# A change to a kernel

A Trainium2 kernel in raw Bass. Each change is traced through the code before it is run; then its result is given, and at the end why.

## The inputs

From the reference program:

~~~python
kernel_name = 'mk_macaron_d2_jaxref_r8_6a3c23'
~~~

The reference program's inputs, by name, type and shape:

~~~text
L0_attn_hidden_states: float32 [1, 1024, 512]
L0_attn_Wq: float32 [512, 4096]
L0_attn_bq: float32 [4096]
L0_attn_Wk: float32 [512, 4096]
L0_attn_bk: float32 [4096]
L0_attn_Wv: float32 [512, 4096]
L0_attn_bv: float32 [4096]
L0_attn_Wo: float32 [4096, 512]
L0_attn_bo: float32 [512]
L0_attn_gq: float32 [4096]
L0_attn_gk: float32 [4096]
L0_ffn_w12: float32 [1024, 512]
L0_ffn_b12: float32 [1024]
L0_ffn_w3: float32 [512, 512]
L0_ffn_b3: float32 [512]
L1_attn_Wq: float32 [4096, 512]
L1_attn_bq: float32 [4096]
L1_attn_Wk: float32 [1024, 512]
L1_attn_bk: float32 [1024]
L1_attn_Wv: float32 [1024, 512]
L1_attn_bv: float32 [1024]
L1_attn_Wo: float32 [512, 4096]
L1_attn_M: float32 [8, 128, 128]
L1_attn_z: float32 [8, 128]
L1_ffn_w_gate: float32 [1376, 512]
L1_ffn_w_up: float32 [1376, 512]
L1_ffn_w_down: float32 [512, 1376]
~~~

## The kernel

This version passes the check below. Parts that the changes do not touch are left out, as marked.

~~~python
from contextlib import ExitStack
import concourse.bass as bass
from concourse import mybir
F32 = mybir.dt.float32
F32R = mybir.dt.float32r
ALU = mybir.AluOpType
ACT = mybir.ActivationFunctionType
AX = mybir.AxisListType
P = 128
TOK = 1024
DM = 512
NT = TOK // P
KB = DM // P
HALF = 512
NH = TOK // HALF
# ... lines 16 to 32 left out
KVH = 8
REP = HEADS // KVH
# ... lines 35 to 108 left out
class Prefetch:
# ... lines 110 to 132 left out
    def high(self, act):
        act.wait_ge(self.s_in, 16)
        self.nc.scalar.activation(self.first.hi[:, :self.n], self.first.raw[:, :self.n], ACT.Copy)\
            .then_inc(self.s_hi, 1)
    def low(self, eng, engine):
        eng.wait_ge(self.s_hi, 1)
        engine.tensor_tensor(self.first.lo[:, :self.n], self.first.raw[:, :self.n],
                                     self.first.hi[:, :self.n], ALU.subtract).then_inc(self.s_lo, 1)
# ... lines 141 to 148 left out
class ValuePrefetch:
# ... lines 150 to 155 left out
    def high(self, act):
        act.wait_ge(self.s_in, 16)
        self.nc.scalar.activation(self.weights.hi[:], self.weights.raw[:], ACT.Copy).then_inc(self.s_hi, 1)
    def low(self, eng, engine):
        eng.wait_ge(self.s_hi, 1)
        engine.tensor_tensor(self.weights.lo[:], self.weights.raw[:], self.weights.hi[:], ALU.subtract)\
# ... lines 162 to 175 left out
class LayerNorm:
# ... lines 177 to 205 left out
    def normalise(self, v, k):
        nc = self.nc
        t = k - 2
        if 0 <= t < NT:
            v.wait_ge(self.s_rstd, t + 1)
            wait(v, self.s_T, t - 1)
            nc.vector.tensor_scalar(self.xn[:, t % 2, :], self.core.x[:, t, :], self.meanvar[:, t, 0:1],
                                    self.rstd[:, t:t + 1], ALU.subtract, ALU.mult).then_inc(self.s_xn, 1)
        for t in [k - 3] if k < NT else {NT + 1: [NT - 3], NT + 2: [NT - 2, NT - 1]}.get(k, []):
            if t >= 0:
                v.wait_ge(self.s_hi, t + 1)
                nc.vector.tensor_tensor(self.lo[:, :, t * P:(t + 1) * P], self._psum(t),
                                        self.hi[:, :, t * P:(t + 1) * P], ALU.subtract).then_inc(self.s_lo, 1)
# ... lines 219 to 221 left out
    def variance(self, pool, k):
        nc = self.nc
        if k < NT:
            pool.wait_ge(self.s_aggr, k + 1)
            nc.gpsimd.tensor_scalar(self.var[:, k:k + 1], self.meanvar[:, k, 1:2], LN_EPS, None, ALU.add)\
                .then_inc(self.s_var, 1)
    def newton(self, pool, k):
        nc = self.nc
        t = k - 1
        if 0 <= t < NT:
# ... lines 232 to 238 left out
            nc.gpsimd.tensor_scalar(self.corr[:, c], self.corr[:, c], -0.5, 1.5, ALU.mult, ALU.add)\
# ... lines 240 to 243 left out
    def scalar(self, act, k):
        self.high(act, k)
        self.root(act, k)
        if self.keep is not None:
            for t in [k - 4] if k < self.STEPS - 1 else [NT - 2, NT - 1]:
                if t >= 0:
                    act.wait_ge(self.s_lo, t + 1)
                    for i, part in enumerate(self.keep):
                        last = self.nc.scalar.activation(part[:, :, t * P:(t + 1) * P],
                                                         self._psum(t)[:, 2 * i:2 * i + 2, :], ACT.Copy)
                    last.then_inc(self.s_kept, 1)
    def high(self, act, k):
        t = k - 3
        if 0 <= t < NT:
            act.wait_ge(self.s_T, t + 1)
            self.nc.scalar.activation(self.hi[:, :, t * P:(t + 1) * P], self._psum(t), ACT.Copy)\
# ... lines 260 to 310 left out
def setup_block(core, ins, following, ahead):
    nc, ln = core.nc, core.ln
    SIZE = NT // NH
    with ExitStack() as ctx:
# ... lines 315 to 342 left out
        def _(v):
# ... lines 344 to 348 left out
            def variances(i):
                c = batch(i)
                v.wait_ge(s_aggr, SIZE * (i + 1))
                nc.vector.tensor_scalar(ln.var[:, c], ln.meanvar[:, c, 1], LN_EPS, None, ALU.add).then_inc(s_var, 1)
            def roots(i):
# ... lines 354 to 362 left out
                nc.vector.scalar_tensor_tensor(out=ln.rstd[:, c], in0=ln.corr[:, c], scalar=1.5, in1=ln.r0[:, c],
                                               op0=ALU.add, op1=ALU.mult).then_inc(s_rstd, 1)
            def normalise(t):
                v.wait_ge(s_rstd, t // SIZE + 1)
                wait(v, s_T, t - 1)
                nc.vector.tensor_scalar(ln.xn[:, t % 2, :], core.x[:, t, :], ln.meanvar[:, t, 0:1],
                                        ln.rstd[:, t:t + 1], ALU.subtract, ALU.mult).then_inc(s_xn, 1)
            def low(t):
                v.wait_ge(s_hi, t + 1)
                nc.vector.tensor_tensor(ln.lo[:, :, t * P:(t + 1) * P], psum(t), ln.hi[:, :, t * P:(t + 1) * P],
                                        ALU.subtract).then_inc(s_lo, 1)
# ... lines 374 to 399 left out
        def _(act):
# ... lines 401 to 404 left out
            def high(t):
                act.wait_ge(s_T, t + 1)
                nc.scalar.activation(ln.hi[:, :, t * P:(t + 1) * P], psum(t), ACT.Copy).then_inc(s_hi, 1)
# ... lines 408 to 434 left out
def ffn0_block(core, ins, tag, following, ahead, weights=None):
    nc = core.nc
    x, xT = core.x, core.ln
    with ExitStack() as ctx:
# ... lines 439 to 461 left out
        units = [(mb, th) for mb in range(MB0) for th in range(NH)]
        def tok(th):
            return slice(th * HALF, (th + 1) * HALF)
# ... lines 465 to 487 left out
        def _(pool):
# ... lines 489 to 491 left out
            for u, (mb, th) in enumerate(units):
                nc.gpsimd.tensor_tensor(x[:, u, :], x[:, u, :], b3[:], ALU.add).then_inc(biased, 1)
                pool.wait_ge(h_hi_done, u + 1)
                nc.gpsimd.tensor_tensor(h_lo[:, mb, tok(th)], h[:, u % 2, :], h_hi[:, mb, tok(th)], ALU.subtract)\
                    .then_inc(h_lo_done, 1)
                if th == 0:
                    pool.wait_ge(w3_hi_done, mb + 1)
                    nc.gpsimd.tensor_tensor(w3_lo[:, mb, :], w3[:, mb, :], w3_hi[:, mb, :], ALU.subtract)\
# ... lines 500 to 503 left out
        def _(v):
            for u, (mb, th) in enumerate(units):
                x1, x2 = core.bank(2 * (u % 2)), core.bank(2 * (u % 2) + 1)
                if th == 0 and mb + 1 < MB0:
                    v.wait_ge(w_hi_done, mb + 1)
                    nxt = w[(mb + 1) % 2]
                    nc.vector.tensor_tensor(nxt.lo[:], nxt.raw[:], nxt.hi[:], ALU.subtract).then_inc(w_lo_done, 1)
# ... lines 511 to 515 left out
                nc.vector.scalar_tensor_tensor(out=gated[:, u % 2, :], in0=x1, scalar=b12[:, mb:mb + 1],
                                               in1=sig[:, u % 2, :], op0=ALU.add, op1=ALU.mult)\
# ... lines 518 to 520 left out
                nc.vector.scalar_tensor_tensor(out=h[:, u % 2, :], in0=x2, scalar=b12[:, MB0 + mb:MB0 + mb + 1],
                                               in1=gated[:, u % 2, :], op0=ALU.add, op1=ALU.mult)\
                    .then_inc(h_done, 1)
            for k in range(ln.STEPS):
                ln.vector_first(v, k)
                if k < NT:
                    v.wait_ge(down_done, k + 1)
                    v.wait_ge(biased, k + 2)
                    nc.vector.scalar_tensor_tensor(out=x[:, k, :], in0=core.bank(4 + k % 2), scalar=0.5,
                                                   in1=x[:, k, :], op0=ALU.mult, op1=ALU.add).then_inc(added, 1)
# ... lines 531 to 533 left out
        def _(act):
            def w_split(b):
# ... lines 536 to 538 left out
                nc.scalar.activation(w[b % 2].hi[:], w[b % 2].raw[:], ACT.Copy).then_inc(w_hi_done, 1)
            def split(u):
                mb, th = units[u]
                act.wait_ge(h_done, u + 1)
                nc.scalar.activation(h_hi[:, mb, tok(th)], h[:, u % 2, :], ACT.Copy).then_inc(h_hi_done, 1)
            for u, (mb, th) in enumerate(units):
                if th == 0 and mb + 1 < MB0:
# ... lines 546 to 554 left out
                if th == 0:
                    act.wait_ge(w3_in, 16)
                    nc.scalar.activation(w3_hi[:, mb, :], w3[:, mb, :], ACT.Copy).then_inc(w3_hi_done, 1)
# ... lines 558 to 563 left out
        def _(pe):
            for u, (mb, th) in list(enumerate(units))[1:]:
                wait(pe, w_lo_done, mb)
                wait(pe, h_done, u - 1)
                for part in range(2):
                    last = product(nc, core.bank(2 * (u % 2) + part), [
                        (w[mb % 2].parts((part * KB + k) * P), (xT.hi[:, k, tok(th)], xT.lo[:, k, tok(th)]))
# ... lines 571 to 588 left out
def qkv_block(core, ins, scratch, values):
    nc = core.nc
    with ExitStack() as ctx:
# ... lines 592 to 595 left out
        QUADS, UNITS, EARLY, WITHIN, BODY = 4, 8, 5, 1, 6
# ... lines 597 to 658 left out
        def tail_units(g):
            return range(EARLY, BODY) if is_first(g) else range(UNITS if is_last(g) else BODY)
        def head(j, kind):
# ... lines 662 to 691 left out
        def _(sp):
# ... lines 693 to 696 left out
            def store(g, j, kind):
                n = nth(g, j) * 4 + kind + 1
                def there(name):
                    return scratch[name][bass.ds(g * GROUP + head(j, kind), 1), :,
# ... lines 701 to 710 left out
            def store_values(g, u):
                dst = scratch["v"][bass.ds(g * GROUP, GROUP), :, u, :].rearrange("h p d -> p h d")
                sp.wait_ge(v_res_done, g * UNITS + u + 1)
                sp.dma_start(dst, v_res[u % 2][:].rearrange("p (h d) -> p h d", h=GROUP))\
                    .then_inc(core.tail_stored if is_last(g) and u >= UNITS - 2 else v_stored[u % 2], 16)
# ... lines 716 to 719 left out
            def body(g):
                for j in range(QUADS):
                    if j >= 2 and not is_last(g) or j < 2 and not is_first(g):
                        load(g + j // 2, (j + 2) % QUADS)
                    if j == 0 and not is_first(g):
                        for u in range(BODY, UNITS):
                            store_values(g - 1, u)
                        src = ins["bv"][bass.ds(g * HALF, HALF)].partition_broadcast(P)
                        sp.wait_ge(v_res_done, g * UNITS)
# ... lines 729 to 766 left out
        def _(pool):
            def sums_of_weights(g, j, fourth):
# ... lines 769 to 771 left out
                if fourth:
                    wait(pool, late_lo, c)
                    pool.wait_ge(s_made, c * 4 + 3)
                    nc.gpsimd.tensor_tensor(s[3], a12, s[1], ALU.subtract).then_inc(s_made, 1)
# ... lines 776 to 778 left out
                nc.gpsimd.tensor_tensor(s[0], a21, a22, ALU.add).then_inc(s_made, 1)
                nc.gpsimd.tensor_tensor(s[2], a11, a21, ALU.subtract).then_inc(s_made, 1)
                pool.wait_ge(s_made, c * 4 + 1)
                nc.gpsimd.tensor_tensor(s[1], s[0], a11, ALU.subtract).then_inc(s_made, 1)
            def add_square(g, j, kind):
# ... lines 784 to 787 left out
                nc.gpsimd.tensor_tensor(part, part, sq[square(0, j, kind) % 4], ALU.add).then_inc(acc_done, 1)
            def add_output_bias(t):
                pool.wait_ge(bo_in, 16)
                nc.gpsimd.tensor_tensor(core.x[:, t, :], core.x[:, t, :], bo, ALU.add).then_inc(bo_added, 1)
# ... lines 792 to 822 left out
        def _(act):
            def high_blocks(g, j):
# ... lines 825 to 827 left out
                nc.scalar.activation(o[:, 0:2 * PART].rearrange("p (k c) -> p k c", k=KB), w[:, :, 0, :], ACT.Copy)\
                    .then_inc(early_hi, 1)
            def high_sums(g, j):
                c, o = g * QUADS + j, left_hi[j % 2]
                act.wait_ge(s_made, c * 4 + 3)
                nc.scalar.activation(o[:, S1 * PART:(S3 + 1) * PART].rearrange("p (s n) -> p s n", s=3),
                                     s_raw[:, 0:3, :], ACT.Copy).then_inc(early_hi, 1)
            def high_late(g, j):
                c, w, o = g * QUADS + j, weights(g, j), left_hi[j % 2]
                wait(act, p3_done, c - 1)
                nc.scalar.activation(o[:, A22 * PART:(A22 + 1) * PART].rearrange("p (k c) -> p k c", k=2),
                                     w[:, 2:4, 1, :], ACT.Copy).then_inc(late_hi, 1)
                act.wait_ge(s_made, c * 4 + 4)
                nc.scalar.activation(o[:, S4 * PART:(S4 + 1) * PART], s_raw[:, 3, :], ACT.Copy)\
                    .then_inc(late_hi, 1)
            def shared(g, j, kind):
                n, m = nth(g, j), square(g, j, kind)
                act.wait_ge(c_done[kind], g * QUADS + j + 1)
                if is_query(j):
                    wait(act, q_stored[kind], n * 32)
                    nc.scalar.activation(q_hi[kind][:], res[kind][:], ACT.Copy,
                                         scale=gain_now[:, head(j, kind):head(j, kind) + 1]).then_inc(q_hi_done, 1)
                wait(act, acc_done, m - 1)
                nc.scalar.activation(sq[square(0, j, kind) % 4], res[kind][:], ACT.Square).then_inc(sq_done, 1)
            def bias(j, kind):
                return bias_now[j % 2][:, head(j, kind):head(j, kind) + 1]
# ... lines 854 to 868 left out
            def split_values(g, k):
                act.wait_ge(v_in, g * 16)
                wait(act, v_done, g * UNITS)
                nc.scalar.activation(values.hi[:, k, :], values.raw[:, k, :], ACT.Copy).then_inc(v_hi_done, 1)
            def high_right(k, h, n):
                b = (slice(None), slice(k, k + 2), slice(h * HALF, (h + 1) * HALF))
                act.wait_ge(t_made, n)
                nc.scalar.activation(t_hi[b], of_raw(k, h), ACT.Copy).then_inc(t_hi_done, 1)
# ... lines 877 to 925 left out
            nc.scalar.activation(core.first.hi[:], core.kn, ACT.Copy).then_inc(k0_hi_done, 1)
# ... lines 927 to 933 left out
        def _(v):
            def low(g, j, done, n, a, b, src, k):
                hi, lo = left_hi[j % 2], left_lo[j % 2]
                v.wait_ge(done, (g * QUADS + j) * 2 + n)
                return nc.vector.tensor_tensor(lo[:, a * PART:b * PART].rearrange("p (k n) -> p k n", k=k), src,
                                               hi[:, a * PART:b * PART].rearrange("p (k n) -> p k n", k=k),
                                               ALU.subtract)
# ... lines 941 to 951 left out
            def q_low(g, j, kind):
                if is_query(j):
                    v.wait_ge(q_hi_done, nth(g, j) * 4 + kind + 1)
                    nc.vector.scalar_tensor_tensor(out=q_lo[kind][:], in0=res[kind][:],
                                                   scalar=gain_now[:, head(j, kind):head(j, kind) + 1],
                                                   in1=q_hi[kind][:], op0=ALU.mult, op1=ALU.subtract)\
                        .then_inc(q_lo_done, 1)
            def evict(g, j, kind, bank, kept):
                res_free(v, g, j, kind)
                nc.vector.tensor_tensor(res[kind][:], bank, kept, ALU.add).then_inc(c_done[kind], 1)
# ... lines 962 to 976 left out
            def keep_u2(g, j):
# ... lines 978 to 980 left out
                nc.vector.tensor_scalar(u2[j % 2], e_bank(j), bias_now[j % 2][:, head(j, C12):head(j, C12) + 1], None,
                                        ALU.add).then_inc(u2_kept, 1)
            def split_values(g, k):
                v.wait_ge(v_hi_done, g * KB - KB + k + 1)
                nc.vector.tensor_tensor(values.lo[:, k, :], values.raw[:, k, :], values.hi[:, k, :], ALU.subtract)\
                    .then_inc(v_lo_done, 1)
            def evict_values(g, u):
                if not is_first(g) or u >= FIRST:
                    v.wait_ge(v_done, g * UNITS + u + 1)
                v.wait_ge(bv_in, g * 16 + 16)
                wait(v, v_stored[u % 2], (g * 4 + u // 2) * 16)
                nc.vector.tensor_tensor(v_res[u % 2][:], values_bank(g, u), bv[:], ALU.add).then_inc(v_res_done, 1)
            def factors():
                v.wait_ge(sums_done, 1)
                nc.vector.tensor_scalar(ms, SUMS_BANK[:, 0:2 * NT].rearrange("p (a t) -> p a t", a=2),
                                        1.0 / INNER, RMS_EPS, ALU.mult, ALU.add).then_inc(ms_done, 1)
# ... lines 997 to 1003 left out
                nc.vector.tensor_scalar(corr, corr, -0.5, 1.5, ALU.mult, ALU.add).then_inc(rs_done, 1)
# ... lines 1005 to 1012 left out
            def first_key():
# ... lines 1014 to 1020 left out
                nc.vector.tensor_tensor(core.first.lo[:], core.kn, core.first.hi[:], ALU.subtract)\
# ... lines 1022 to 1031 left out
            def low_right(k, h, n):
                b = (slice(None), slice(k, k + 2), slice(h * HALF, (h + 1) * HALF))
                v.wait_ge(t_hi_done, n)
                nc.vector.tensor_tensor(t_lo[b], of_raw(k, h), t_hi[b], ALU.subtract).then_inc(t_lo_done, 1)
            nc.vector.tensor_tensor(f[0][0], f[0][1], f[0][0], ALU.subtract).then_inc(t_made, 1)
# ... lines 1037 to 1039 left out
            nc.vector.tensor_tensor(f[0][1], f[1][1], f[0][1], ALU.subtract).then_inc(t_made, 1)
# ... lines 1041 to 1044 left out
            nc.vector.tensor_tensor(f[1][1], f[1][1], f[0][0], ALU.subtract).then_inc(t_made, 1)
# ... lines 1046 to 1050 left out
            def body(g):
                for j in range(QUADS):
# ... lines 1053 to 1062 left out
                    if j == 0 and is_first(g):
                        v.wait_ge(t_made, 3)
                        nc.vector.tensor_tensor(f[1][0], f[1][0], f[1][1], ALU.subtract).then_inc(t_made, 1)
# ... lines 1066 to 1100 left out
                for u in units[1:]:
# ... lines 1102 to 1106 left out
                    if is_last(g) and u == UNITS - 2:
# ... lines 1108 to 1110 left out
        def _(pe):
# ... lines 1112 to 1136 left out
            def values_unit(g, u):
# ... lines 1138 to 1140 left out
                if not is_first(g) or u >= EARLY:
                    wait(pe, v_res_done, g * UNITS + u - (1 if u < 2 else 2))
# ... lines 1143 to 1162 left out
            def spread():
                pe.wait_ge(diag_done, 1)
                for th in range(NH):
                    last = nc.tensor.matmul(core.bank(th), ones[:], diag[:, 4 * th:4 * th + 4, :],
# ... lines 1167 to 1170 left out
            def body(g):
# ... lines 1172 to 1202 left out
                for u in tail_units(g):
# ... lines 1204 to 1211 left out
                    if is_last(g) and u == UNITS - 2:
                        first_scores()
            groups(pe, body)
def attention_block(core, ins, scratch, following, ahead):
# ... lines 1216 to 1219 left out
    BODY = 2 * NT
    STEPS = HEADS * NT
    with ExitStack() as ctx:
# ... lines 1223 to 1285 left out
        def _(sp):
            def load(dst, src, h, arrived):
                sp.dma_start(dst, src[bass.ds(h, 1)].rearrange("a p n -> p (a n)")).then_inc(arrived, 16)
            def head(h, hp):
# ... lines 1290 to 1301 left out
            head(0, 0)
            sp.wait_ge(core.tail_stored, 2 * 16)
            head(1, 1)
            with sp.Fori(1, HEADS // 2) as i:
                for hp in range(2):
                    head(2 * i + hp, hp)
            prefetch.load(sp)
        @block.gpsimd
        def _(pool):
            def part_lo(dst, a, b, done, count, arrived):
                pool.wait_ge(arrived, count)
                nc.gpsimd.tensor_tensor(dst, a, b, ALU.subtract).then_inc(done, 1)
# ... lines 1314 to 1342 left out
        def _(act):
            def k_split(h, hp):
                wait(act, kn_done, h)
                wait(act, s_scores, (h - 1) * NT)
                nc.scalar.activation(k2[hp][0], kn[:], ACT.Copy).then_inc(k_hi, 1)
            def v_part(h, hp):
                act.wait_ge(v_in, (h + 1) * 16)
                wait(act, s_pv, 2 * h - 2)
                nc.scalar.activation(v2[hp][0], v_raw[:], ACT.Copy).then_inc(v_hi, 1)
            def step(i, l):
                p = BODY * i + l
                if l % 4 == OUT_LAG % 4 and exists(i, l, OUT_LAG):
# ... lines 1355 to 1357 left out
                    nc.scalar.activation(y2[jp][0][:], core.bank(PV_BANK), ACT.Copy).then_inc(s_y_hi, 1)
                if exists(i, l, T_LAG):
                    q = p - T_LAG
                    J, jp, _, w = lagging(i, l, T_LAG)
                    for b in range(2):
# ... lines 1363 to 1365 left out
                        nc.scalar.activation(
                            pT2[jp][0][:, 4 * b:4 * b + 4, w * P:(w + 1) * P],
                            T_BANKS[:, b * HALF:(b + 1) * HALF].rearrange("p (k n) -> p k n", k=4),
                            ACT.Copy).then_inc(s_pT_hi, 1)
# ... lines 1370 to 1383 left out
                if l % NT == 5 and exists(i, l):
# ... lines 1385 to 1387 left out
                    nc.scalar.activation(o2[par][0][:], o_raw[:], ACT.Copy).then_inc(o_hi, 1)
# ... lines 1389 to 1396 left out
        def _(v):
            def step(i, l):
                p = BODY * i + l
                if l % 4 == OUT_LAG % 4 and exists(i, l, OUT_LAG):
                    J, jp, _, _ = lagging(i, l, OUT_LAG)
                    v.wait_ge(s_y_hi, J + 1)
                    nc.vector.tensor_tensor(y2[jp][1][:], core.bank(PV_BANK), y2[jp][0][:], ALU.subtract)\
# ... lines 1404 to 1411 left out
                if exists(i, l, T_LAG):
                    q = p - T_LAG
                    _, jp, _, w = lagging(i, l, T_LAG)
                    for b in range(2):
                        v.wait_ge(s_pT_hi, 2 * q + b + 1)
                        out = (slice(None), slice(4 * b, 4 * b + 4), slice(w * P, (w + 1) * P))
                        nc.vector.tensor_tensor(
                            pT2[jp][1][out], T_BANKS[:, b * HALF:(b + 1) * HALF].rearrange("p (k n) -> p k n", k=4),
                            pT2[jp][0][out], ALU.subtract).then_inc(s_pT_lo, 1)
# ... lines 1421 to 1424 left out
                if exists(i, l, WO_LAG):
# ... lines 1426 to 1432 left out
                    nc.vector.scalar_tensor_tensor(out=x[:, tile, :], in0=core.bank(WO_BANK), scalar=rsums[:, c:c + 1],
                                                   in1=x[:, tile, :], op0=ALU.mult, op1=ALU.add)\
# ... lines 1435 to 1505 left out
class Truncation:
# ... lines 1507 to 1528 left out
    def nearest(self, v, n):
# ... lines 1530 to 1532 left out
        self.nc.vector.tensor_scalar(self.near[:, s, :], self.mag[:, s, :], ROUND, ROUND, ALU.add, ALU.subtract)\
# ... lines 1534 to 1537 left out
    def lower(self, engine, eng, n):
        s = n % 2
        eng.wait_ge(self.s_over, n + 1)
        engine.tensor_tensor(self.near[:, s, :], self.near[:, s, :], self.over[:, s, :], ALU.subtract)\
# ... lines 1542 to 1547 left out
def ffn1_block(core, ins, tag, following=None, ahead=None, out=None):
    nc = core.nc
    x, xT = core.x, core.ln
    with ExitStack() as ctx:
# ... lines 1552 to 1596 left out
        def _(pool):
            for b in range(IB):
                pool.wait_ge(wd_hi_done, b + 1)
                nc.gpsimd.tensor_tensor(wd_lo[:, b, :], wd[b % 2][:], wd_hi[:, b, :], ALU.subtract)\
                    .then_inc(wd_lo_done, 1)
                for th in range(NH):
                    tr.lower(nc.gpsimd, pool, NH * b + th)
                    tr.signed(nc.gpsimd, pool, NH * b + th, inter[:, b, th * HALF:(th + 1) * HALF])
# ... lines 1605 to 1617 left out
        def _(act):
            def w_split(b):
                wait(act, w_in[b % 2], 16 * (b // 2))
                wait(act, up_done, NH * (b - 1) - 1)
                nc.scalar.activation(w[b % 2].hi[:], w[b % 2].raw[:], ACT.Copy).then_inc(w_hi_done, 1)
            for n in range(UP_UNITS + 1):
                if n < UP_UNITS:
                    b, th = n // NH, n % NH
                    if th == 0:
# ... lines 1627 to 1629 left out
                        nc.scalar.activation(wd_hi[:, b, :], wd[b % 2][:], ACT.Copy).then_inc(wd_hi_done, 1)
# ... lines 1631 to 1646 left out
        def _(v):
            def w_split(b):
                v.wait_ge(w_hi_done, b)
                nc.vector.tensor_tensor(w[b % 2].lo[:], w[b % 2].raw[:], w[b % 2].hi[:], ALU.subtract)\
                    .then_inc(w_lo_done, 1)
            for n in range(UP_UNITS + 1):
                if n < UP_UNITS:
                    b, th = n // NH, n % NH
                    if th == 0 and b + 1 < IB:
# ... lines 1656 to 1668 left out
            def add(t):
                v.wait_ge(tr.s_out, UP_UNITS + t + 1)
                nc.vector.scalar_tensor_tensor(out=x[:, t, :], in0=q8[:, t % 2, :], scalar=0.5, in1=x[:, t, :],
                                               op0=ALU.mult, op1=ALU.add).then_inc(added, 1)
            for k in range(NT + AFTER):
# ... lines 1674 to 1683 left out
                if k - LN_LAG in range(NT):
                    add(k - LN_LAG)
# ... lines 1686 to 1692 left out
        def _(pe):
            for n in range(1, UP_UNITS):
                b, th = n // NH, n % NH
                s = slice(th * HALF, (th + 1) * HALF)
# ... lines 1697 to 1719 left out
def retrieval_block(core, ins, following, ahead):
    nc = core.nc
    x, xT = core.x, core.ln
    with ExitStack() as ctx:
# ... lines 1724 to 1733 left out
        WO_RING = 3
        wo = [sb(f"wo{i}", [P, 2, DM]) for i in range(WO_RING)]
        wo_hi, wo_lo = sb("wo_hi", [P, KVH, DM], F32R), sb("wo_lo", [P, KVH, DM], F32R)
# ... lines 1737 to 1739 left out
        ret_hi, ret_lo = sb("ret_hi", [P, KVH, TOK], F32R), sb("ret_lo", [P, KVH, TOK], F32R)
        bq = core.ln.spare[:, 0:KVH]
        den = rden = core.ln.spare[:, KVH:KVH + 2 * TH].rearrange("p (m t) -> p m t", m=2)
        w.append(Chunk(nc, ctx, "rt_w2", HEADW, raw=raws[0], pad=whole(HEADW)))
        w_in = [sem(f"w_in{i}") for i in range(2)]
        bq_in, wo_in = sem("bq_in"), [sem(f"wo_in{i}") for i in range(WO_RING)]
        w_hi_done, w_lo_done = sem("w_hi_done"), sem("w_lo_done")
        wo_pairs, wo_summed, wo_hi_done, wo_lo_done = (
            sem(n) for n in ("wo_pairs", "wo_summed", "wo_hi_done", "wo_lo_done"))
        q_done, neg_done, er_done, sig_done, sig_hi_done, sig_lo_done = (
            sem(n) for n in ("q_done", "neg_done", "er_done", "sig_done", "sig_hi_done", "sig_lo_done"))
        nd_done, den_done, rden_done, ret_done, ret_T, ret_hi_done, ret_lo_done = (
            sem(n) for n in ("nd_done", "den_done", "rden_done", "ret_done", "ret_transposed", "ret_hi_done",
                             "ret_lo_done"))
        y_done, added = sem("y_done"), sem("added")
        block = core.open_block(ctx)
        UNITS = KVH * NH
        LAG = 2
        def tok(n):
            return slice(n % NH * HALF, (n % NH + 1) * HALF)
        def wo_sum(h):
            return wo[(2 * h + 1) % WO_RING][:, 0, :]
        def nd_bank(m, pair):
            return core.bank(2 + 2 * (m % 2) + pair).rearrange("p (t n) -> p t n", t=2)
        @block.sync
        def _(sp):
            sp.dma_start(bq, ins["bq1T"]).then_inc(bq_in, 16)
            for h in range(KVH):
                for p in (2 * h, 2 * h + 1):
                    wait(sp, wo_lo_done if (p - WO_RING) % 2 else wo_summed, (p - WO_RING) // 2 + 1)
                    sp.dma_start(wo[p % WO_RING][:], ins["wo1T"][h, p % 2 * 2:p % 2 * 2 + 2]
                                 .rearrange("g e n -> e g n")).then_inc(wo_in[p % WO_RING], 16)
                if h + 2 < KVH:
                    wait(sp, w_lo_done, h)
                    sp.dma_start(raws[h % 2][:, :HEADW], ins["heads"][h + 2]).then_inc(w_in[h % 2], 16)
            sp.wait_ge(nd_done, NH * (KVH - 1))
            sp.wait_ge(w_lo_done, KVH - 1)
            prefetch.load(sp)
        @block.gpsimd
        def _(pool):
            def w_low(h):
                i, raw = h % RING, raws[h % 2]
                pool.wait_ge(w_hi_done, h)
                nc.gpsimd.tensor_tensor(w[i].lo[:, :HEADW], raw[:, :HEADW], w[i].hi[:, :HEADW], ALU.subtract)\
                    .then_inc(w_lo_done, 1)
            w_low(1)
            for n in range(UNITS):
                h, th = n // NH, n % NH
                pool.wait_ge(sig_hi_done, n + 1)
                nc.gpsimd.tensor_tensor(sig_lo[:, n % 2, :], sig[:, n % 2, :], sig_hi[:, n % 2, :], ALU.subtract)\
                    .then_inc(sig_lo_done, 1)
                two = wo[n % WO_RING]
                pool.wait_ge(wo_in[n % WO_RING], 16 * (n // WO_RING + 1))
                nc.gpsimd.tensor_tensor(two[:, 0, :], two[:, 0, :], two[:, 1, :], ALU.add).then_inc(wo_pairs, 1)
                if th == 1 and h + 2 < KVH:
                    w_low(h + 2)
            prefetch.low(pool, nc.gpsimd)
            for k in range(ln.STEPS):
                ln.gpsimd(pool, k)
        @block.scalar
        def _(act):
            def w_split(h):
                wait(act, w_in[h % 2], 16 * (h // 2))
                wait(act, nd_done, NH * (h + 1 - RING))
                nc.scalar.activation(w[h % RING].hi[:, :HEADW], raws[h % 2][:, :HEADW], ACT.Copy)\
                    .then_inc(w_hi_done, 1)
            w_split(1)
            act.wait_ge(bq_in, 16)
            for n in range(UNITS + LAG + 1):
                if n < UNITS:
                    h, th = n // NH, n % NH
                    act.wait_ge(neg_done, n + 1)
                    nc.scalar.activation(sig[:, n % 2, :], sig[:, n % 2, :], ACT.Exp)
                    wait(act, sig_done, n - 1)
                    nc.scalar.activation(r[:, n % 2, :], core.bank(n % 2), ACT.Relu, bias=bq[:, h:h + 1])\
                        .then_inc(er_done, 1)
                m = n - LAG - 1
                if m >= 0:
                    act.wait_ge(ret_T, m + 1)
                    nc.scalar.activation(ret_hi[:, m // NH, tok(m)], core.bank(6 + m % 2), ACT.Copy)\
                        .then_inc(ret_hi_done, 1)
                if n < UNITS:
# ... lines 1822 to 1830 stand in the diff
            for k in range(ln.STEPS):
# ... lines 1832 to 1837 stand in the diff
                if n < UNITS:
                    wait(v, q_done, n)
                    wait(v, sig_lo_done, n - 1)
# ... lines 1841 to 1846 stand in the diff
                        nc.vector.tensor_scalar_add(den[:, m % 2, 2 * pair:2 * pair + 2], nd_bank(m, pair)[:, :, HD],
                                                    RET_EPS).then_inc(den_done, 1)
                    v.wait_ge(den_done, 2 * m + 2)
                    nc.vector.reciprocal(rden[:, m % 2, :], den[:, m % 2, :]).then_inc(rden_done, 1)
                    v.wait_ge(rden_done, m + 1)
                    wait(v, ret_T, m - 1)
                    for pair in range(2):
                        two = slice(2 * pair, 2 * pair + 2)
                        nc.vector.tensor_tensor(ret[:, m % 2, two, :], nd_bank(m, pair)[:, :, 0:HD],
                                                rden[:, m % 2, two].unsqueeze(2).broadcast_to([P, 2, HD]), ALU.mult)\
                            .then_inc(ret_done, 1)
                if n < UNITS:
# ... lines 1859 to 1877 stand in the diff
                    v.wait_ge(y_done, k + 1)
                    nc.vector.tensor_tensor(x[:, k, :], core.bank(k % 2), x[:, k, :], ALU.add)\
                        .then_inc(added, 1)
                    v.wait_ge(added, k + 1)
                ln.vector(v, k)
        @block.tensor
        def _(pe):
            def project(t, heads):
                s = slice(t * P, (t + 1) * P)
                return product(nc, core.bank(t % 2), [
                    ((ret_hi[:, h, s], ret_lo[:, h, s]), (wo_hi[:, h, :], wo_lo[:, h, :])) for h in heads],
                    start=heads[0] == 0, stop=heads[-1] == KVH - 1)
            def num_den(m):
                pe.wait_ge(sig_lo_done, m + 1)
                wait(pe, ret_done, 2 * (m - 1))
                for t in range(TH):
                    s = slice(t * P, (t + 1) * P)
                    last = product(nc, nd_bank(m, t // 2)[:, t % 2, 0:MZ], [
                        ((sig_hi[:, m % 2, s], sig_lo[:, m % 2, s]), w[m // NH % RING].parts(KB * HD, MZ))])
                last.then_inc(nd_done, 1)
            def back(m):
                pe.wait_ge(ret_done, 2 * m + 2)
                wait(pe, ret_lo_done, m - 1)
                for t in range(TH):
                    last = nc.tensor.transpose(core.bank(6 + m % 2)[:, t * P:(t + 1) * P], ret[:, m % 2, t, :],
                                               core.ident[:])
                last.then_inc(ret_T, 1)
            for n in range(UNITS):
                wait(pe, w_lo_done, n // NH)
                wait(pe, er_done, n - 1)
                if n == 0:
                    continue
                product(nc, core.bank(n % 2), [
                    (w[n // NH % RING].parts(k * HD), (xT.hi[:, k, tok(n)], xT.lo[:, k, tok(n)]))
                    for k in range(KB)]).then_inc(q_done, 1)
                if n >= LAG:
                    num_den(n - LAG)
                if n >= LAG + 1:
                    back(n - LAG - 1)
# ... lines 1917 to 1929 stand in the diff
                    pe.wait_ge(ret_lo_done, UNITS - NH + k * P // HALF + 1)
                    wait(pe, added, k - 1)
                    project(k, rest if k < 2 else ready + rest).then_inc(y_done, 1)
                if k == 0:
                    back(UNITS - 1)
                ln.tensor(pe, k)
def macaron(nc, ins, out):
    scratch = {n: nc.dram_tensor(f"scratch_{n}", [HEADS, P, TOK], F32).ap() for n in ("k", "q_hi", "q_lo")}
    v = nc.dram_tensor("scratch_v", [HEADS, P, NT, HD], F32).ap()
    scratch["v"] = v
    scratch["v_flat"] = v.rearrange("h p t d -> h p (t d)")
    with ExitStack() as ctx:
        core = Core(nc, ctx)
        setup_block(core, ins, following=tuple(ins["w12"][b] for b in range(3)), ahead=ffn0_first)
        with ExitStack() as attention:
            core.open_attention(attention)
            with ExitStack() as projection:
                values = ValueWeights(core, projection)
                ffn0_block(core, ins, "f0a", following=(ins["Wv"][0], *(ins["Wqk"][j] for j in range(4))), ahead=lambda core: values_first(core, values),
                           weights=values)
                qkv_block(core, ins, scratch, values)
            attention_block(core, ins, scratch, following=tuple(ins["w12"][b] for b in range(3)), ahead=ffn0_first)
        ffn0_block(core, ins, "f0b", following=(ins["wgu"][0], ins["wgu"][1]), ahead=ffn1_first)
        ffn1_block(core, ins, "f1a", following=(ins["heads"][0], ins["heads"][1]), ahead=retrieval_first)
        retrieval_block(core, ins, following=(ins["wgu"][0], ins["wgu"][1]), ahead=ffn1_first)
        ffn1_block(core, ins, "f1b", out=out)
def kernel(**inputs):
    import numpy as np
    import concourse.bacc as bacc
    from concourse.bass_utils import run_bass_kernel_spmd
    a = {n: np.asarray(v) for n, v in inputs.items()}
    c = np.ascontiguousarray
    def blocks(w, n=P):
        return c(w.reshape(-1, n, w.shape[1]).transpose(1, 0, 2))
    def chunks(w, n=HALF):
        return c(w.reshape(KB, P, -1, n).transpose(2, 1, 0, 3))
    def cols(b):
        return c(b.reshape(-1, P).T)
    def padded(w):
        z = np.zeros((IB * P, w.shape[1]), w.dtype)
        z[:w.shape[0]] = w
        return z
    def paired(u, w):
        u, w = (m.reshape(-1, P, KB, P) for m in (u, w))
        return c(np.stack([u, w], axis=1).transpose(0, 4, 1, 3, 2).reshape(-1, P, 2 * KB * P))
    wq1 = a["L1_attn_Wq"].reshape(KVH, REP, HD, KB, P)[:, 0].transpose(0, 3, 2, 1)
    arrays = {
        "x": c(a["L0_attn_hidden_states"].reshape(TOK, DM)),
        "w12": paired(a["L0_ffn_w12"][:M0], a["L0_ffn_w12"][M0:]), "b12T": cols(a["L0_ffn_b12"]),
        "w3T": blocks(a["L0_ffn_w3"].T), "b3": c(a["L0_ffn_b3"]),
        "Wqk": c(np.stack([chunks(a["L0_attn_Wq"], 2 * HD), chunks(a["L0_attn_Wk"], 2 * HD)], axis=1)
                 .reshape(-1, P, KB * 2 * HD)), "Wv": chunks(a["L0_attn_Wv"]),
        "Wo": c(a["L0_attn_Wo"].reshape(HEADS, HD, DM)), "bo": c(a["L0_attn_bo"]),
        "bq": cols(a["L0_attn_bq"]), "bk": cols(a["L0_attn_bk"]), "bv": c(a["L0_attn_bv"]),
        "gq": cols(a["L0_attn_gq"]), "gk": cols(a["L0_attn_gk"]),
        "wgu": paired(padded(a["L1_ffn_w_gate"]), padded(a["L1_ffn_w_up"])),
        "wdT": padded(a["L1_ffn_w_down"].T).reshape(IB, P, DM),
        "heads": c(np.concatenate([wq1.reshape(KVH, P, KB * HD), a["L1_attn_M"],
                                   a["L1_attn_z"][:, :, None], np.zeros((KVH, P, 1), np.float32)], axis=2)),
        "bq1T": cols(a["L1_attn_bq"].reshape(KVH, REP, HD)[:, 0].reshape(-1)),
        "wo1T": c(a["L1_attn_Wo"].T.reshape(KVH, REP, HD, DM)),
    }
    nc = bacc.Bacc("TRN2", target_bir_lowering=False, num_devices=1)
    ins = {n: nc.dram_tensor(f"in_{n}", v.shape, mybir.dt.from_np(v.dtype), kind="ExternalInput").ap()
           for n, v in arrays.items()}
    out = nc.dram_tensor("out_x", (TOK, DM), F32, kind="ExternalOutput").ap()
    macaron(nc, ins, out)
    r = run_bass_kernel_spmd(nc, [{f"in_{n}": v for n, v in arrays.items()}], core_ids=[0])
    return r.results[0]["out_x"].reshape(1, TOK, DM)
~~~

## The check

Each version is built for the chip and then run in the instruction-level simulator with its race detector on. The run must end, and the outputs must be finite and agree with the reference within bounds. A version can fail by a data race, a semaphore race, a deadlock, NaN or inf, wrong values, a read of memory that it has not written, or a refusal by the build. The simulator fills memory that was never written with NaN and refuses most reads of bytes that still belong to an earlier tile.

## Change 1, to the kernel above

~~~diff
--- before.py
+++ after.py
@@ -1822,9 +1822,10 @@
                     act.wait_ge(sig_done, n + 1)
                     wait(act, nd_done, n - 1)
                     nc.scalar.activation(sig_hi[:, n % 2, :], sig[:, n % 2, :], ACT.Copy).then_inc(sig_hi_done, 1)
-                if n % NH == 1 and n > 1:
-                    act.wait_ge(wo_summed, n // NH)
-                    nc.scalar.activation(wo_hi[:, n // NH - 1, :], wo_sum(n // NH - 1), ACT.Copy).then_inc(wo_hi_done, 1)
+                if n % NH == 1 and 1 < n < UNITS or n == UNITS:
+                    head = n // NH - 1
+                    act.wait_ge(wo_summed, head + 1)
+                    nc.scalar.activation(wo_hi[:, head, :], wo_sum(head), ACT.Copy).then_inc(wo_hi_done, 1)
                 if n % NH == 1 and n // NH + 2 < KVH:
                     w_split(n // NH + 2)
             prefetch.high(act)
@@ -1832,6 +1833,14 @@
                 ln.scalar(act, k)
         @block.vector
         def _(v):
+            def sum_out(head):
+                v.wait_ge(wo_pairs, NH * (head + 1))
+                nc.vector.tensor_tensor(wo_sum(head), wo[2 * head % WO_RING][:, 0, :], wo_sum(head),
+                                        ALU.add).then_inc(wo_summed, 1)
+            def low_out(head):
+                v.wait_ge(wo_hi_done, head + 1)
+                nc.vector.tensor_tensor(wo_lo[:, head, :], wo_sum(head), wo_hi[:, head, :], ALU.subtract)\
+                    .then_inc(wo_lo_done, 1)
             v.wait_ge(bq_in, 16)
             for n in range(UNITS + LAG + 1):
                 h, th = n // NH, n % NH
@@ -1841,6 +1850,8 @@
                     nc.vector.tensor_scalar(sig[:, n % 2, :], core.bank(n % 2), bq[:, h:h + 1], 0.0,
                                             ALU.add, ALU.min).then_inc(neg_done, 1)
                 m = n - LAG
+                if n == UNITS + 1:
+                    low_out(KVH - 1)
                 if 0 <= m < UNITS:
                     v.wait_ge(nd_done, m + 1)
                     for pair in range(2):
@@ -1859,19 +1870,17 @@
                     v.wait_ge(er_done, n + 1)
                     nc.vector.tensor_tensor(sig[:, n % 2, :], sig[:, n % 2, :], r[:, n % 2, :], ALU.add)\
                         .then_inc(sig_done, 1)
+                if n == UNITS:
+                    sum_out(KVH - 1)
                 m = n - LAG - 1
                 if m >= 0:
                     v.wait_ge(ret_hi_done, m + 1)
                     nc.vector.tensor_tensor(ret_lo[:, m // NH, tok(m)], core.bank(6 + m % 2),
                                             ret_hi[:, m // NH, tok(m)], ALU.subtract).then_inc(ret_lo_done, 1)
-                if th == 1 and 1 <= h <= KVH:
-                    v.wait_ge(wo_hi_done, h)
-                    nc.vector.tensor_tensor(wo_lo[:, h - 1, :], wo_sum(h - 1), wo_hi[:, h - 1, :], ALU.subtract)\
-                        .then_inc(wo_lo_done, 1)
-                if th == 0 and 1 <= h <= KVH:
-                    v.wait_ge(wo_pairs, NH * h)
-                    nc.vector.tensor_tensor(wo_sum(h - 1), wo[2 * (h - 1) % WO_RING][:, 0, :], wo_sum(h - 1),
-                                            ALU.add).then_inc(wo_summed, 1)
+                if th == 1 and 1 <= h < KVH:
+                    low_out(h - 1)
+                if th == 0 and 1 <= h < KVH:
+                    sum_out(h - 1)
             for k in range(ln.STEPS):
                 ln.vector_first(v, k)
                 if k < NT:
@@ -1917,13 +1926,15 @@
             ready, rest = list(range(KVH - 2)), [KVH - 2, KVH - 1]
             pe.wait_ge(wo_lo_done, KVH - 2)
             pe.wait_ge(ret_lo_done, NH * (KVH - 2))
-            pe.wait_ge(er_done, UNITS)
+            pe.wait_ge(er_done, UNITS - 1)
             project(0, ready)
             num_den(UNITS - 2)
             back(UNITS - 3)
-            project(1, ready)
+            pe.wait_ge(er_done, UNITS)
+            project(1, ready[:3])
+            back(UNITS - 2)
+            project(1, ready[3:])
             num_den(UNITS - 1)
-            back(UNITS - 2)
             pe.wait_ge(wo_lo_done, KVH)
             for k in range(ln.STEPS):
                 if k < NT:
~~~

### Trace

1. The hunks in order.
   - Scalar: the last head's `wo_hi` copy moves from n=17 to n=16. Same semaphores `wo_summed`, `wo_hi_done`.
   - Vector: new helpers `sum_out` and `low_out` carry the old bodies, on the `wo` ring, `wo_hi`, `wo_lo`.
   - Vector: `low_out(KVH - 1)` runs at n=UNITS+1 ahead of the `nd_done` wait.
   - Vector: `sum_out(KVH - 1)` runs at n=UNITS ahead of the `ret_lo` subtraction. The regular calls are limited to `h < KVH`.
   - Tensor: the first `er_done` wait drops from 16 to 15, a wait for 16 is added later, `project(1, ready)` splits into 3+3 heads, and `back(14)` moves between the halves, ahead of `num_den(15)`. Banks 0, 1, 6 and 4/5.

2. Constants: TOK=1024 and HALF=512 give NH=2; KVH=8, UNITS=16, LAG=2, WO_RING=3. The loops on Scalar and Vector run n=0..18. P=128 makes a unit four token tiles.

3. Scalar condition: `n % NH == 1 and 1 < n < UNITS or n == UNITS`. Trips n=3,5,...,15 give heads 0..6; n=16 gives head 7; n=17 gives nothing. Each waits `wo_summed >= head + 1`, as the old `n // NH` did. At n=3: head 0, value 1. At n=9: head 3, value 4. At n=15: head 6, value 7. At n=16: head 7, value 8. Eight copies, eight increments, no head repeated or skipped.

4. Vector helper counts. `sum_out(h - 1)` with th=0 and h=1..7 runs at n=2..14 for heads 0..6; n=16 runs head 7, total 8. `low_out(h - 1)` with th=1 runs at n=3..15 for heads 0..6; n=17 runs head 7, total 8. At n=16 and n=17 h is 8, so the regular calls do not fire a second time. Waits are `wo_pairs >= 2*(head+1)` and `wo_hi_done >= head+1`, the same values as the removed lines.

5. Does the last sum read loaded and paired data? `sum_out(7)` reads `wo[14 % 3]`, slot 2, and `wo_sum(7)`, slot 15%3=0. It waits `wo_pairs >= 16`, the Pool add at n=15. Pool there waits `wo_in[0] >= 16*6=96`: slot 0 holds pieces 0,3,6,9,12,15, six loads. The load of piece 15 waits for piece 12, even, so `wo_summed >= 7`, which `sum_out(6)` gives at n=14. Piece 14 waits for piece 11, odd, `wo_lo_done >= 6`, from `low_out(5)` at n=13. Neither load depends on the moved calls. No piece 16 exists, so slots 0 and 2 are not reloaded before `low_out(7)`.

6. Is the last raw/hi pair ordered for `low_out(7)`? The sum's increment 8 is waited on by Scalar before `wo_hi[:, 7, :]`, and Vector waits `wo_hi_done >= 8`. The same-engine read of Vector's own sum is therefore closed by a semaphore round trip.

7. Is bank 0 free when PE waits only `er_done >= 15`? That count is the Relu of unit 14, which read `core.bank(0)`. Vector's min/add on the same bank gave `neg_done` 15, waited for by Scalar before Exp. Unit 15 lives in bank 1. `project(0, ready)` writes only bank 0, so units 0..14 being done suffices. The operands: `ret_lo_done >= 12` covers units 0..11, which is heads 0..5, and `wo_lo_done >= 6` covers the same heads. Nothing else touches bank 0.

8. Is bank 1 still protected? `pe.wait_ge(er_done, UNITS)` stands before `project(1, ready[:3])`. Unit 15's Relu is the sixteenth increment and follows its `neg_done`. That covers both readers.

9. Does the split damage the accumulation? `project` uses `start=heads[0] == 0` and `stop=heads[-1] == KVH - 1`. For [0,1,2]: start true, stop false. For [3,4,5]: start false. For [6,7] at k=1: start false, stop true. Only one start reaches bank 1. Between the halves `back(14)` writes `core.bank(6)`. The Trainium skill on PSUM confines a `first_mm` clear to the bank containing the output, so bank 1's bits survive; later writes to banks 4, 5, 0 and 7 leave them too.

10. Could `back(14)` overwrite or read early? It waits `ret_done >= 30`, units 0..14 at two each, so `ret` slot 0 is filled. It waits `ret_lo_done >= 13`, unit 12 subtracted, the previous tenant of bank 6; the high copy of unit 12 came before that subtraction. Both hold whether or not `num_den(15)` has been issued.

11. Does moving `num_den(15)` behind `back(14)` make a cycle? `ret_done` 30 comes from Vector n=16, m=14, which needs `nd_done >= 15` and `ret_T >= 13`. `num_den(14)` stands earlier on PE, itself needing `sig_lo_done >= 15` and `ret_done >= 26`; `back(12)` is in the n=15 trip. No part needs `nd_done` 16. `num_den(15)` then waits `sig_lo_done >= 16` and `ret_done >= 28`, both reachable from the n=15 trips. Its banks 4,5 were last read for unit 13, whose `ret_done` is 28.

12. The PE wait for `er_done` 16 follows `back(13)`. Relu 15 needs `neg_done` 16, hence `q_done` 15 and `sig_lo_done` 14. Those come from PE's n=15 product and Pool n=13. No cycle through the new wait.

13. The n=16 trips together. Scalar waits `ret_T >= 14`, given by `back(13)`, copies `ret_hi`, then waits `wo_summed >= 8`. Vector does m=14, then `sum_out(7)`, whose `wo_pairs` 16 needs `sig_hi_done` 16 from Scalar n=15. Scalar's n=15 waits `wo_summed >= 7` only after that increment. Vector then waits `ret_hi_done >= 14`, which Scalar issued before its `wo_summed` wait. Neither direction blocks.

14. The n=17 trips. Vector waits `wo_hi_done >= 8`, released by Scalar n=16, before `nd_done >= 16`. PE reaches `num_den(15)` without anything from `low_out(7)`. Scalar n=17 waits `ret_T >= 15` from `back(14)`. Vector then gives `ret_lo_done` 15.

15. The tail. PE waits `wo_lo_done >= 8`; at k=0, `ret_lo_done >= 14+0+1=15`; projects heads 6,7; then `back(15)` waits `ret_done >= 32` and `ret_lo_done >= 14`. `ret_T` 16 lets Scalar and Vector finish n=18. Scalar's `prefetch.high` still follows `ret_T` 16, so it cannot precede `num_den(15)`. Sync's prefetch waits are unchanged values of `nd_done` 14 and `w_lo_done` 7; both are counted by the same units as before.

16. Weighing: no new allocation, operand type or semaphore appears. The riskiest new access is the early write of bank 0 by `project(0, ready)`, closed by `pe.wait_ge(er_done, UNITS - 1)` since unit 14 is bank 0's last user. Next is `back(14)` inside the open bank 1 group, closed by its separate bank and its two waits. The forecast is that the run ends with correct values.

Verdict before the run: it passes the check (chance of passing: 95 in 100).

### Result

The version passed the check. It also gave the right result on a Trainium2 chip.

## Why change 1 passed

A near version deadlocked:

~~~text
DeadlockException: Deadlock detected!
simulate(): machine quiescent with 19 timeline(s) still parked — deadlock:
  core 0 I-10223: parked on SemWait { wait: SyncWait { sync_type: semaphore, id: 172, ant_name: Some("rt_wo_lo_done"), wait_mode: sem_ge_imm, wait_value: Some(1), wait_reg: None }, receive_overhead_ns: 0 }
  core 0 I-10282: parked on SemWait { wait: SyncWait { sync_type: semaphore, id: 177, ant_name: Some("rt_w_hi_done"), wait_mode: sem_ge_imm, wait_value: Some(3), wait_reg: None }, receive_overhead_ns: 35 }
[cut]
~~~

From that version to this one:

~~~diff
--- before.py
+++ after.py
@@ -1824,5 +1824,5 @@
                     nc.scalar.activation(sig_hi[:, n % 2, :], sig[:, n % 2, :], ACT.Copy).then_inc(sig_hi_done, 1)
                 if n % NH == 1 and 1 < n < UNITS or n == UNITS:
-                    head = (n + 1) // NH - 1
+                    head = n // NH - 1
                     act.wait_ge(wo_summed, head + 1)
                     nc.scalar.activation(wo_hi[:, head, :], wo_sum(head), ACT.Copy).then_inc(wo_hi_done, 1)
~~~

The easiest place to break is the head index in Scalar's `wo_hi` copy, because `n == UNITS` joins the odd trips. `head = n // NH - 1` fits both: n=3,5,...,15 give heads 0..6 and n=16 gives head 7, one copy and one increment each. The wait `wo_summed >= head + 1` always names a sum that Vector issues before it needs the copy.

The near version's `(n + 1) // NH - 1` gives head 1 at n=3, so Scalar waits for `wo_summed >= 2`. Vector issues `sum_out(1)` only at n=4, behind `low_out(0)` at n=3, which waits for `wo_hi_done >= 1`. That increment stands behind Scalar's wait, so the cycle closes.

The printed message fits the fallout. The `rt_wo_lo_done` wait for 1 is likely Sync's load of piece 4, since `low_out(0)` never ran. The `rt_w_hi_done` wait for 3 is likely Pool's `w_low(3)`: Scalar's `w_split(3)` follows the blocked copy. The two waits that close the cycle are not in the printed part. The rule, a wait whose increment lies behind it in a loop of queues, comes from the code; the message shows only waiters.

On Tensor, `er_done >= 15` covers bank 0's last unit, 14, and `er_done >= 16` precedes the first projection write of bank 1.

The trace in hindsight. Step 3 decided it, with step 4: heads 0..7 are copied once each, and both waits match the sums. Steps 13 and 14 close the same cycle at the last trips. Steps 7 to 11 close the Tensor reorder by counts: 15 Relus for bank 0, 16 for bank 1, `ret_done` 30 for `back(14)`. Step 9's list of writes between the parts of bank 1's group does not discuss the call `ln.tensor(pe, k)` at k=0, whose body is left out. The simulator pass and the correct chip result are consistent with that group surviving.

To carry over. When a loop's last copy is moved to a trip of the other parity, evaluate the new index at the first odd trip as well as the moved one, and check that the sum it waits for is issued before the other queue waits for the copy.
